# A change to a kernel

A Trainium2 kernel in raw Bass. Each change is traced through the code before it is run; then its result is given, and at the end why.

## The kernel

This version passes the check below.

~~~python
from contextlib import ExitStack
import concourse.bass as bass
import concourse.mybir as mybir
import numpy as np
F32 = mybir.dt.float32
F32R = mybir.dt.float32r
I32 = mybir.dt.int32
ALU = mybir.AluOpType
ACT = mybir.ActivationFunctionType
F, D, P = 32, 64, 128
BATCH, BLK = 2048, 512
NBLK = BATCH // BLK
TB = BLK // P
DUO = 2 * D
NPAIR = F * (F - 1) // 2
NM = F // 2
GROUPS = list(range(F - 2, -1, -1))
DUOS = [(i, m) for i in GROUPS for m in sorted(range((i + 1) // 2, NM), reverse=i == 0)]
NDUO = len(DUOS)
NUNIT = NDUO // 2
NQUAD = NDUO // 4
QCH = 16
NCH = NQUAD // QCH
NGRP = len(GROUPS)
FIRST = {i: next(d for d, (g, _) in enumerate(DUOS) if g == i) for i in GROUPS}
LAST = {i: max(d for d, (g, _) in enumerate(DUOS) if g == i) for i in GROUPS}
LAST_UNIT = {m: max(d for d, (_, k) in enumerate(DUOS) if k == m) // 2 for m in range(NM)}
NROWS = 4
NWRAW = 2
NPROD = 4
NLEFT = 3
NTWICE = 3
LAG = 4
W_AHEAD = 3
W_PART = 4 * QCH
def pair_index(i, j):
    return i * F - i * (i + 1) // 2 + (j - i - 1)
def halves(d):
    i, m = DUOS[d]
    return [pair_index(i, j) if j > i else None for j in (2 * m, 2 * m + 1)]
EMPTY = [d for d in range(NDUO) if halves(d)[0] is None]
def quad_runs(n):
    runs = []
    for c, p in enumerate(h for d in range(4 * n, 4 * n + 4) for h in halves(d)):
        if p is None:
            continue
        if runs and runs[-1][0] + runs[-1][2] == c and runs[-1][1] + runs[-1][2] == p:
            runs[-1][2] += 1
        else:
            runs.append([c, p, 1])
    return [(c * D, p, k) for c, p, k in runs]
def quad_spans(n):
    spans = []
    for c, _, k in quad_runs(n):
        if spans and spans[-1][1] == c:
            spans[-1][1] = c + k * D
        else:
            spans.append([c, c + k * D])
    return spans
def z_row(d):
    return d // (4 * QCH), 32 * (d % 4) + 2 * (d // 4 % QCH)
def twice_slots():
    slots, place = {}, 0
    for i in GROUPS:
        slots[i] = place % NTWICE
        place += 2 if i in (8, 5) else 1
    return slots
SLOT = twice_slots()
def before_in_ring(slots, order, x):
    at = order.index(x)
    for k in range(at - 1, at - 1 - len(order), -1):
        if slots[order[k]] == slots[x]:
            return (0 if k >= 0 else -1), order[k]
def block_steps():
    before = {d: [] for d in range(NDUO)}
    at = 0
    for i in GROUPS[2:]:
        _, user = before_in_ring(SLOT, GROUPS, i)
        free = FIRST[min(i + 2, F - 2)] if user != i + 2 else FIRST[i + 1]
        if i % 2 == 1:
            at_lo = min(at + 4, FIRST[i])
            before[at_lo].append(("lo", i // 2, 0))
            free = max(free, min(at_lo + 4, FIRST[i]))
        at = max(at, free)
        before[at].append(("f", i, 0))
        if i % 2 == 0 and i > 0:
            before[at].append(("x", i // 2 - 1, 0))
    for at, kind, v in ((4, "x", NM - 1), (6, "lo", NM - 1), (8, "f", F - 2), (8, "x", NM - 2),
                        (11, "lo", NM - 2), (13, "f", F - 3)):
        before[FIRST[0] + at].append((kind, v, 1))
    steps = []
    for d in range(NDUO):
        steps += before[d] + [("left", d, 0)]
        n, rest = divmod(d - 3 - LAG, 4)
        if rest == 0:
            steps.append(("sum", n % NQUAD, 0 if n >= 0 else -1))
    return steps
PROLOGUE = [("x", NM - 1, 0), ("lo", NM - 1, 0), ("f", F - 2, 0),
            ("x", NM - 2, 0), ("lo", NM - 2, 0), ("f", F - 3, 0)]
STEPS = block_steps()
def steps_of(first, last):
    steps = [s for s in STEPS if not (first and s[2] < 0) and not (last and s[2] > 0)]
    if last:
        steps += [(kind, v, 0) for kind, v, o in STEPS if o < 0]
    return (PROLOGUE if first else []) + steps
F_COUNT = {i: F - 1 - i for i in GROUPS}
X_COUNT = {m: NM - m for m in range(NM)}
def wait(engine, semaphore, value):
    if not isinstance(value, int) or value > 0:
        engine.wait_ge(semaphore, value)
def over_blocks(engine, body):
    body(0, True, False)
    with engine.Fori(1, NBLK - 1) as b:
        body(b, False, False)
    body(NBLK - 1, False, True)
def build(nc, t):
    H1, H2 = t["W_top2"].shape
    ND = t["dense_ctx"].shape[1]
    K1, K2 = H1 // P, H2 // P
    tables = [t[f"tbl_{f}"] for f in range(F)]
    w_top1 = t["W_top1"]
    z_dram = nc.dram_tensor("z_dram", (NBLK, P, NCH, BLK), F32, kind="Internal").ap()
    w1_dram = nc.dram_tensor("w1_dram", (P, NCH, H1), F32, kind="Internal").ap()
    with ExitStack() as ctx:
        sb = lambda name, shape, dt=F32: ctx.enter_context(nc.sbuf_tensor(name, shape, dt))
        ps = lambda name, shape: ctx.enter_context(nc.psum_tensor(name, shape, F32))
        sem = lambda name: ctx.enter_context(nc.semaphore(name))
        ident = sb("ident", [P, P])
        pick = sb("pick", [P, 64])
        w_raw = sb("w_raw", [P, NWRAW, 4 * DUO])
        xT = sb("xT", [P, NM, BLK])
        x_parts = sb("x_parts", [P, 2, BLK], F32R)
        x_twice = sb("x_twice", [P, NTWICE, 2, BLK], F32R)
        rows = sb("rows", [P, NROWS, TB, 2, D])
        prod = sb("prod", [P, NPROD, 2, BLK])
        z_out = sb("z_out", [P, BLK])
        ids_now = sb("ids_now", [P, TB, F], I32)
        with nc.sbuf_tensor("w_split_a", [P, W_PART, DUO], F32R) as w_a, \
                nc.sbuf_tensor("w_split_b", [P, NDUO - W_PART, DUO], F32R) as w_b:
            pass
        w1 = sb("w1", [P, NCH, H1])
        w2 = sb("w2", [P, K1, H2])
        w1d = sb("w1d", [ND, H1])
        w3 = sb("w3", [P, K2])
        b1 = sb("b1", [P, K1])
        b2 = sb("b2", [P, K2])
        dense = sb("dense", [P, BATCH // P, ND])
        zT = [sb(f"zT{b}", [P, NCH, BLK]) for b in range(NBLK)]
        h1T = sb("h1T", [P, 2, K1, BLK])
        h2T = sb("h2T", [P, 2, K2, BLK])
        denseT = sb("denseT", [ND, BATCH])
        y_sb = sb("y_sb", [1, BATCH])
        N_TOP_IN = 7
        def w_cols(d, a, e):
            part, d = (w_a, d) if d < W_PART else (w_b, d - W_PART)
            return part[:, :, :].rearrange("p d c -> p (d c)")[:, DUO * d + a:DUO * d + e]
        left = ps("left", [P, 2 * NLEFT, BLK])
        z_ps = ps("z_ps", [P, BLK])
        x_ps = ps("x_ps", [P, BLK])
        h1_ps, h2_ps, y_ps, d_ps = left[:, 0:2, :], left[:, 2:4, :], left[0:1, 4, :], x_ps[0:ND, :]
        ids_loaded = sem("ids_loaded")
        const_set = sem("const_set")
        consts = sem("consts")
        w_zeroed = sem("w_zeroed")
        rows_loaded = [sem(f"rows_loaded{r}") for r in range(NROWS)]
        w_loaded = [sem(f"w_loaded{r}") for r in range(NWRAW)]
        w_hi = sem("w_hi")
        w_ready = sem("w_ready")
        pairs_begun = sem("pairs_begun")
        x_in_psum = sem("x_in_psum")
        x_ready = sem("x_ready")
        x_hi = sem("x_hi")
        x_lo = sem("x_lo")
        f_ready = sem("f_ready")
        left_done = sem("left_done")
        prod_ready = sem("prod_ready")
        sum_done = sem("sum_done")
        z_copied = sem("z_copied")
        z_stored = sem("z_stored")
        w1_moved = sem("w1_moved")
        top_in = sem("top_in")
        zT_in = [sem(f"zT_in{b}") for b in range(NBLK)]
        d_in_psum = sem("d_in_psum")
        d_ready = sem("d_ready")
        h1_in_psum = sem("h1_in_psum")
        h1_ready = sem("h1_ready")
        h2_in_psum = sem("h2_in_psum")
        h2_ready = sem("h2_ready")
        y_in_psum = sem("y_in_psum")
        y_ready = sem("y_ready")
        y_out = sem("y_out")
        block = ctx.enter_context(nc.Block())
        @block.sync
        def _(sp):
            def store_z(b, c):
                sp.wait_ge(z_copied, NCH * b + c + 1)
                sp.dma_start(z_dram[b, :, c, :], z_out[:, :]).then_inc(z_stored, 16)
            for n in range(NQUAD):
                if n >= NWRAW:
                    sp.wait_ge(w_ready, n - NWRAW + 1)
                for c, p, k in quad_runs(n):
                    for half in (0, D):
                        sp.dma_start(w_raw[half:half + D, n % NWRAW, c:c + k * D].rearrange("d (p e) -> d p e", e=D),
                                     t["L0_rec_W"][p:p + k, :, :].rearrange("p d e -> d p e")).then_inc(w_loaded[n % NWRAW], 16)
                if n % QCH == 8 and n > QCH:
                    store_z(0, n // QCH - 1)
            store_z(0, NCH - 1)
            sp.wait_ge(w_zeroed, 1)
            zeros = w_cols(EMPTY[0], 0, D)[0:8, :].bitcast(F32)
            for c in range(NCH):
                for d in range(4 * QCH * c, 4 * QCH * (c + 1)):
                    _, r = z_row(d)
                    lower, upper = halves(d)
                    if lower is None:
                        sp.dma_start(w1_dram[r, c, :].rearrange("(a n) -> a n", n=D), zeros).then_inc(w1_moved, 16)
                        sp.dma_start(w1_dram[r + 1:r + 2, c, :], w_top1[upper:upper + 1, :]).then_inc(w1_moved, 16)
                    else:
                        sp.dma_start(w1_dram[r:r + 2, c, :], w_top1[lower:lower + 2, :]).then_inc(w1_moved, 16)
                store_z(1, c)
            with sp.Fori(2, NBLK - 1) as b:
                for c in range(NCH):
                    store_z(b, c)
            store_z(NBLK - 1, 0)
            sp.wait_ge(left_done, NDUO * (NBLK - 1) + W_PART)
            sp.wait_ge(w1_moved, 16 * (NDUO + len(EMPTY)))
            sp.wait_ge(z_stored, 16 * NCH * (NBLK - 1))
            sp.dma_start(w1[:, :, :], w1_dram[:, :, :]).then_inc(top_in, 16)
            sp.dma_start(w2[:, :, :], t["W_top2"].rearrange("(k p) n -> p k n", p=P)).then_inc(top_in, 16)
            sp.dma_start(w1d[:, :], w_top1[NPAIR:NPAIR + ND, :]).then_inc(top_in, 16)
            sp.dma_start(dense[:, :, :], t["dense_ctx"].rearrange("(t p) k -> p t k", p=P)).then_inc(top_in, 16)
            sp.dma_start(b1[:, :], t["b_top1"].rearrange("(k p) -> p k", p=P), allow_slow_non_contiguous=True).then_inc(top_in, 16)
            sp.dma_start(b2[:, :], t["b_top2"].rearrange("(k p) -> p k", p=P), allow_slow_non_contiguous=True).then_inc(top_in, 16)
            sp.dma_start(w3[:, :], t["W_top3"].rearrange("(k p) o -> p (k o)", p=P), allow_slow_non_contiguous=True).then_inc(top_in, 16)
            for b in range(2):
                sp.dma_start(zT[b][:, :, :], z_dram[b, :, :, :]).then_inc(zT_in[b], 16)
            for c in range(1, NCH - 1):
                store_z(NBLK - 1, c)
            sp.wait_ge(left_done, NDUO * NBLK)
            for b in range(2, NBLK - 1):
                sp.dma_start(zT[b][:, :, :], z_dram[b, :, :, :]).then_inc(zT_in[b], 16)
            store_z(NBLK - 1, NCH - 1)
            sp.wait_ge(z_stored, 16 * NCH * NBLK)
            sp.dma_start(zT[NBLK - 1][:, :, :], z_dram[NBLK - 1, :, :, :]).then_inc(zT_in[NBLK - 1], 16)
            sp.wait_ge(y_ready, NBLK)
            sp.dma_start(t["y"].rearrange("b o -> o b"), y_sb[:, :]).then_inc(y_out, 16)
            sp.wait_ge(y_out, 16)
        @block.gpsimd
        def _(pool):
            nc.gpsimd.memset(ident[:, :], 0.0).then_inc(const_set, 1)
            nc.gpsimd.memset(pick[:, :], 0.0).then_inc(const_set, 1)
            pool.wait_ge(const_set, 2)
            nc.gpsimd.affine_select(out=ident[:, :], in_=ident[:, :], compare_op=ALU.not_equal, fill=1.0,
                                    base=0, pattern=[[-1, P]], channel_multiplier=1).then_inc(consts, 1)
            pool.wait_ge(consts, 1)
            nc.gpsimd.memset(pick[0:D, 30:31], 1.0).then_inc(consts, 1)
            pool.wait_ge(consts, 2)
            nc.gpsimd.memset(pick[D:P, 31:32], 1.0).then_inc(consts, 1)
            ids = t["ids"].rearrange("(t p) f -> p t f", p=P)
            def body(b):
                for r in range(NROWS):
                    wait(pool, rows_loaded[r], 16 * 2 * TB * (NM // NROWS) * b)
                pool.dma_start(ids_now[:, :, :], ids[:, bass.ds(b * TB, TB), :]).then_inc(ids_loaded, 16)
                pool.wait_ge(ids_loaded, 16 * b + 16)
                for s in range(NM):
                    m = NM - 1 - s
                    r = s % NROWS
                    wait(pool, x_in_psum, NM * b + s - NROWS + 1)
                    pool.sem_inc(pairs_begun, 1)
                    for f in (2 * m + 1, 2 * m):
                        for k in range(TB):
                            pool.indirect_dma_start(
                                rows[:, r, k, f % 2, :], None, tables[f],
                                bass.IndirectOffsetOnAxis(ap=ids_now[:, k, f:f + 1], axis=0),
                            ).then_inc(rows_loaded[r], 16)
            body(0)
            with pool.Fori(1, NBLK) as b:
                body(b)
        @block.scalar
        def _(act):
            def split_w(n):
                loads = sum(2 * len(quad_runs(k)) for k in range(n % NWRAW, n + 1, NWRAW))
                act.wait_ge(w_loaded[n % NWRAW], 16 * loads)
                for a, e in quad_spans(n):
                    last = nc.scalar.activation(w_cols(4 * n, a, e), w_raw[:, n % NWRAW, a:e], ACT.Copy)
                last.then_inc(w_hi, 1)
            def body(b0, first, final):
                w_next = 0
                for kind, v, o in steps_of(first, final):
                    b = b0 + o
                    if first and kind == "left" and v % 4 == 0:
                        while w_next < min(NQUAD, v // 4 + W_AHEAD):
                            split_w(w_next)
                            w_next += 1
                    if kind == "x":
                        wait(act, x_in_psum, NM * b + X_COUNT[v])
                        wait(act, prod_ready, NUNIT * b - NUNIT + LAST_UNIT[v] + 1)
                        nc.scalar.activation(xT[:, v, :], x_ps[:, :], ACT.Copy).then_inc(x_ready, 1)
                        wait(act, f_ready, NGRP * b + F_COUNT.get(2 * v + 2, 0))
                        nc.scalar.activation(x_parts[:, 0, :], x_ps[:, :], ACT.Copy).then_inc(x_hi, 1)
                    if kind == "f":
                        wait(act, x_lo, NM * b + X_COUNT[v // 2])
                        ob, user = before_in_ring(SLOT, GROUPS, v)
                        wait(act, left_done, NDUO * (b + ob) + LAST[user] + 1)
                        parts = x_parts[D * (v % 2):D * (v % 2) + D, :, :]
                        nc.scalar.activation(x_twice[0:D, SLOT[v], :, :], parts, ACT.Copy)
                        nc.scalar.activation(x_twice[D:P, SLOT[v], :, :], parts, ACT.Copy).then_inc(f_ready, 1)
                    if kind == "sum" and v % QCH == QCH - 1:
                        c = v // QCH
                        wait(act, sum_done, NQUAD * b + v + 1)
                        wait(act, z_stored, 16 * (NCH * b + c))
                        nc.scalar.activation(z_out[:, :], z_ps[:, :], ACT.Copy).then_inc(z_copied, 1)
            over_blocks(act, body)
            for b in range(NBLK):
                act.wait_ge(d_in_psum, b + 1)
                nc.scalar.activation(denseT[:, b * BLK:(b + 1) * BLK], d_ps, ACT.Copy).then_inc(d_ready, 1)
            act.wait_ge(top_in, 16 * N_TOP_IN)
            for b in range(NBLK):
                for q in range(K1):
                    act.wait_ge(h1_in_psum, K1 * b + q + 1)
                    if b >= 2:
                        act.wait_ge(h2_in_psum, K2 * (b - 1))
                    nc.scalar.activation(h1T[:, b % 2, q, :], h1_ps[:, (K1 * b + q) % 2, :], ACT.Relu,
                                         bias=b1[:, q:q + 1]).then_inc(h1_ready, 1)
                for q in range(K2):
                    act.wait_ge(h2_in_psum, K2 * b + q + 1)
                    if b >= 2:
                        act.wait_ge(y_in_psum, b - 1)
                    nc.scalar.activation(h2T[:, b % 2, q, :], h2_ps[:, (K2 * b + q) % 2, :], ACT.Relu,
                                         bias=b2[:, q:q + 1]).then_inc(h2_ready, 1)
                act.wait_ge(y_in_psum, b + 1)
                nc.scalar.activation(y_sb[:, b * BLK:(b + 1) * BLK], y_ps, ACT.Copy).then_inc(y_ready, 1)
        @block.vector
        def _(dve):
            for d in EMPTY:
                last = nc.vector.memset(w_cols(d, 0, D).bitcast(F32), 0.0)
            last.then_inc(w_zeroed, 1)
            def split_w(n):
                dve.wait_ge(w_hi, n + 1)
                for a, e in quad_spans(n):
                    cols = w_cols(4 * n, a, e)[D:P, :]
                    last = nc.vector.tensor_tensor(cols, w_raw[D:P, n % NWRAW, a:e], cols, ALU.subtract)
                last.then_inc(w_ready, 1)
            def body(b0, first, final):
                w_next = 0
                for kind, v, o in steps_of(first, final):
                    b = b0 + o
                    if first and kind == "left" and v % 4 == 0:
                        while w_next < min(NQUAD, v // 4 + W_AHEAD):
                            split_w(w_next)
                            w_next += 1
                    if kind == "lo":
                        wait(dve, x_hi, NM * b + X_COUNT[v])
                        nc.vector.tensor_tensor(x_parts[:, 1, :], x_ps[:, :], x_parts[:, 0, :],
                                                ALU.subtract).then_inc(x_lo, 1)
                    if kind == "left" and v % 2 == 1:
                        u = v // 2
                        m0, m1 = DUOS[v - 1][1], DUOS[v][1]
                        wait(dve, left_done, NDUO * b + v + 1)
                        wait(dve, x_ready, NM * b + X_COUNT[min(m0, m1)])
                        wait(dve, sum_done, NQUAD * b + (u - NPROD) // 2 + 1)
                        if m0 == m1:
                            other = xT[:, m0:m0 + 1, :].to_broadcast([P, 2, BLK])
                        else:
                            step = m1 - m0
                            other = xT[:, m0:m1 + 1:step, :] if step > 0 else xT[:, m0:m1 - 1 if m1 else None:step, :]
                        nc.vector.tensor_tensor(prod[:, u % NPROD, :, :], left[:, 2 * (u % NLEFT):2 * (u % NLEFT) + 2, :],
                                                other, ALU.mult).then_inc(prod_ready, 1)
            over_blocks(dve, body)
        @block.tensor
        def _(pe):
            pe.wait_ge(consts, 3)
            def body(b0, first, final):
                for kind, v, o in steps_of(first, final):
                    b = b0 + o
                    if kind == "x":
                        s = NM - 1 - v
                        wait(pe, rows_loaded[s % NROWS], 16 * 2 * TB * (NM // NROWS * b + s // NROWS + 1))
                        wait(pe, x_ready, NM * b + X_COUNT[v] - 1)
                        wait(pe, x_lo, NM * b + X_COUNT[v] - 1)
                        for k in range(TB):
                            both = rows[:, s % NROWS, k, :, :].rearrange("p f d -> p (f d)")
                            last = nc.tensor.transpose(x_ps[:, k * P:(k + 1) * P], both, ident[:, :])
                        last.then_inc(x_in_psum, 1)
                    if kind == "left":
                        i, u = DUOS[v][0], v // 2
                        if v == FIRST[i]:
                            wait(pe, f_ready, NGRP * b + F_COUNT[i])
                        if first and v % 4 == 0:
                            pe.wait_ge(w_ready, v // 4 + 1)
                        if v % 2 == 0:
                            ob, user = before_in_ring([k % NLEFT for k in range(NUNIT)], list(range(NUNIT)), u)
                            wait(pe, prod_ready, NUNIT * (b + ob) + user + 1)
                        place = 2 * (u % NLEFT) + v % 2
                        for part in range(2):
                            last = nc.tensor.matmul(left[:, place, :], w_cols(v, 0, DUO),
                                                    x_twice[:, SLOT[i], part, :], start=part == 0, stop=part == 1)
                        last.then_inc(left_done, 1)
                    if kind == "sum":
                        wait(pe, prod_ready, NUNIT * b + 2 * v + 2)
                        k = v % QCH
                        if k == 0:
                            wait(pe, z_copied, NCH * b + v // QCH)
                        for q in range(4):
                            last = nc.tensor.matmul(z_ps[32 * q:32 * q + 32, :], pick[:, 30 - 2 * k:62 - 2 * k],
                                                    prod[:, (2 * v + q // 2) % NPROD, q % 2, :],
                                                    start=k == 0, stop=k == QCH - 1)
                        last.then_inc(sum_done, 1)
            over_blocks(pe, body)
            pe.wait_ge(top_in, 16 * N_TOP_IN)
            for b in range(NBLK):
                if b:
                    pe.wait_ge(d_ready, b)
                for k in range(TB):
                    last = nc.tensor.transpose(d_ps[:, k * P:(k + 1) * P], dense[:, TB * b + k, :], ident[:, :])
                last.then_inc(d_in_psum, 1)
            pe.wait_ge(d_ready, NBLK)
            for b in range(NBLK):
                pe.wait_ge(zT_in[b], 16)
                for q in range(K1):
                    n = K1 * b + q
                    if n >= 2:
                        pe.wait_ge(h1_ready, n - 1)
                    for c in range(NCH):
                        nc.tensor.matmul(h1_ps[:, n % 2, :], w1[:, c, q * P:(q + 1) * P], zT[b][:, c, :],
                                         start=c == 0, stop=False)
                    nc.tensor.matmul(h1_ps[:, n % 2, :], w1d[:, q * P:(q + 1) * P], denseT[:, b * BLK:(b + 1) * BLK],
                                     start=False, stop=True).then_inc(h1_in_psum, 1)
                pe.wait_ge(h1_ready, K1 * (b + 1))
                for q in range(K2):
                    n = K2 * b + q
                    if n >= 2:
                        pe.wait_ge(h2_ready, n - 1)
                    for c in range(K1):
                        last = nc.tensor.matmul(h2_ps[:, n % 2, :], w2[:, c, q * P:(q + 1) * P], h1T[:, b % 2, c, :],
                                                start=c == 0, stop=c == K1 - 1)
                    last.then_inc(h2_in_psum, 1)
                pe.wait_ge(h2_ready, K2 * (b + 1))
                if b:
                    pe.wait_ge(y_ready, b)
                for c in range(K2):
                    last = nc.tensor.matmul(y_ps, w3[:, c:c + 1], h2T[:, b % 2, c, :], start=c == 0, stop=c == K2 - 1)
                last.then_inc(y_in_psum, 1)
def kernel(**inputs):
    import concourse.bacc as bacc
    from concourse.bass_utils import run_bass_kernel_spmd
    nc = bacc.Bacc("TRN2", target_bir_lowering=False, num_devices=1)
    arrays, tensors = {}, {}
    for name, value in inputs.items():
        a = np.ascontiguousarray(value)
        arrays[f"in_{name}"] = a
        tensors[name] = nc.dram_tensor(f"in_{name}", a.shape, mybir.dt.from_np(a.dtype), kind="ExternalInput").ap()
    tensors["y"] = nc.dram_tensor("out_y", (BATCH, 1), F32, kind="ExternalOutput").ap()
    build(nc, tensors)
    result = run_bass_kernel_spmd(nc, [arrays], core_ids=[0])
    return result.results[0]["out_y"]
~~~

## The check

Each version is built for the chip and then run in the instruction-level simulator with its race detector on. The run must end, and the outputs must be finite and agree with the reference within bounds. A version can fail by a data race, a semaphore race, a deadlock, NaN or inf, wrong values, a read of memory that it has not written, or a refusal by the build. The simulator fills memory that was never written with NaN and refuses most reads of bytes that still belong to an earlier tile. The race detector takes semaphore waits and drains, with what follows from them, as order. Queue order serves between TensorE's matmuls and transposes, except in the row-tile case below; on another engine it does not order a compute instruction's write after an earlier compute instruction's read, whatever the distance. It also counts as data races, when nothing orders them, two engines on one PSUM bank and 32-partition quadrant, reads included; two matmuls from different row tiles of one tiling mode into one bank and quadrant; and two Pool instructions in which different Q7 cores both read or both write the same 16 partitions, the cores being counted from each operand's start partition. A wait on an engine's compute instruction covers its earlier compute instructions. Most reads of SBUF or PSUM bytes last written under another tensor's name are refused, padding included.

## Change 1, to the kernel above

~~~diff
--- before.py
+++ after.py
@@ -32,16 +32,19 @@
 NTWICE = 3
 LAG = 4
 W_AHEAD = 3
-W_PART = 4 * QCH
+W_PART = 3 * 4 * QCH
+W_VECTOR = 32
+F_VECTOR = 22
 def pair_index(i, j):
     return i * F - i * (i + 1) // 2 + (j - i - 1)
 def halves(d):
     i, m = DUOS[d]
     return [pair_index(i, j) if j > i else None for j in (2 * m, 2 * m + 1)]
 EMPTY = [d for d in range(NDUO) if halves(d)[0] is None]
-def quad_runs(n):
+def loads(n):
+    order = sorted(range(4 * n, 4 * n + 4), key=lambda d: DUOS[d][1]) if DUOS[4 * n][0] == 0 else range(4 * n, 4 * n + 4)
     runs = []
-    for c, p in enumerate(h for d in range(4 * n, 4 * n + 4) for h in halves(d)):
+    for c, p in enumerate(h for d in order for h in halves(d)):
         if p is None:
             continue
         if runs and runs[-1][0] + runs[-1][2] == c and runs[-1][1] + runs[-1][2] == p:
@@ -49,13 +52,16 @@
         else:
             runs.append([c, p, 1])
     return [(c * D, p, k) for c, p, k in runs]
-def quad_spans(n):
+def pieces(n):
+    if DUOS[4 * n][0] == 0:
+        return [(DUO * k + D * (halves(4 * n + k)[0] is None), DUO * (3 - k) + D * (halves(4 * n + k)[0] is None),
+                 DUO - D * (halves(4 * n + k)[0] is None)) for k in range(4)]
     spans = []
-    for c, _, k in quad_runs(n):
-        if spans and spans[-1][1] == c:
-            spans[-1][1] = c + k * D
+    for c, _, k in loads(n):
+        if spans and spans[-1][0] + spans[-1][2] == c:
+            spans[-1][2] += k * D
         else:
-            spans.append([c, c + k * D])
+            spans.append([c, c, k * D])
     return spans
 def z_row(d):
     return d // (4 * QCH), 32 * (d % 4) + 2 * (d // 4 % QCH)
@@ -103,8 +109,11 @@
     if last:
         steps += [(kind, v, 0) for kind, v, o in STEPS if o < 0]
     return (PROLOGUE if first else []) + steps
+F_UPPER = {m: max(0, min(F - 1 - F_VECTOR, F - 1 - (2 * m + 2))) for m in range(NM)}
 F_COUNT = {i: F - 1 - i for i in GROUPS}
 X_COUNT = {m: NM - m for m in range(NM)}
+X_AT = {v: sum(k == "left" for k, _, _ in STEPS[:at]) for at, (kind, v, o) in enumerate(STEPS) if (kind, o) == ("x", 0)}
+TOP_STEPS = [(1, 0), (1, 1), (2, 0), (1, 2), (2, 1), (3, 0), (1, 3), (2, 2), (3, 1), (2, 3), (3, 2), (3, 3)]
 def wait(engine, semaphore, value):
     if not isinstance(value, int) or value > 0:
         engine.wait_ge(semaphore, value)
@@ -121,6 +130,8 @@
     w_top1 = t["W_top1"]
     z_dram = nc.dram_tensor("z_dram", (NBLK, P, NCH, BLK), F32, kind="Internal").ap()
     w1_dram = nc.dram_tensor("w1_dram", (P, NCH, H1), F32, kind="Internal").ap()
+    dense_dram = nc.dram_tensor("dense_dram", (ND, NBLK, BLK), F32, kind="Internal").ap()
+    assert ND == len(EMPTY)
     with ExitStack() as ctx:
         sb = lambda name, shape, dt=F32: ctx.enter_context(nc.sbuf_tensor(name, shape, dt))
         ps = lambda name, shape: ctx.enter_context(nc.psum_tensor(name, shape, F32))
@@ -140,24 +151,25 @@
             pass
         w1 = sb("w1", [P, NCH, H1])
         w2 = sb("w2", [P, K1, H2])
-        w1d = sb("w1d", [ND, H1])
         w3 = sb("w3", [P, K2])
         b1 = sb("b1", [P, K1])
         b2 = sb("b2", [P, K2])
-        dense = sb("dense", [P, BATCH // P, ND])
-        zT = [sb(f"zT{b}", [P, NCH, BLK]) for b in range(NBLK)]
+        zT = sb("zT", [P, NBLK, NCH, BLK])
         h1T = sb("h1T", [P, 2, K1, BLK])
         h2T = sb("h2T", [P, 2, K2, BLK])
-        denseT = sb("denseT", [ND, BATCH])
         y_sb = sb("y_sb", [1, BATCH])
-        N_TOP_IN = 7
+        N_TOP_IN = 5
         def w_cols(d, a, e):
             part, d = (w_a, d) if d < W_PART else (w_b, d - W_PART)
             return part[:, :, :].rearrange("p d c -> p (d c)")[:, DUO * d + a:DUO * d + e]
         left = ps("left", [P, 2 * NLEFT, BLK])
         z_ps = ps("z_ps", [P, BLK])
         x_ps = ps("x_ps", [P, BLK])
-        h1_ps, h2_ps, y_ps, d_ps = left[:, 0:2, :], left[:, 2:4, :], left[0:1, 4, :], x_ps[0:ND, :]
+        h1_ps, h2_ps, y_ps = left[:, 0:2, :], left[:, 2:4, :], left[0:1, 4, :]
+        dense = z_out[:, 0:BATCH // P * ND].rearrange("p (t k) -> p t k", k=ND)
+        dense_ps = left[0:ND, 0:NBLK, :]
+        denseT = prod[0:ND, 2:4, :, :].rearrange("k a b n -> k (a b) n")
+        first_ids_loaded = sem("first_ids_loaded")
         ids_loaded = sem("ids_loaded")
         const_set = sem("const_set")
         consts = sem("consts")
@@ -180,8 +192,12 @@
         w1_moved = sem("w1_moved")
         top_in = sem("top_in")
         zT_in = [sem(f"zT_in{b}") for b in range(NBLK)]
-        d_in_psum = sem("d_in_psum")
-        d_ready = sem("d_ready")
+        dense_in = sem("dense_in")
+        dense_in_psum = sem("dense_in_psum")
+        denseT_ready = sem("denseT_ready")
+        dense_stored = sem("dense_stored")
+        dense_rows_in = sem("dense_rows_in")
+        f_upper = sem("f_upper")
         h1_in_psum = sem("h1_in_psum")
         h1_ready = sem("h1_ready")
         h2_in_psum = sem("h2_in_psum")
@@ -195,24 +211,28 @@
             def store_z(b, c):
                 sp.wait_ge(z_copied, NCH * b + c + 1)
                 sp.dma_start(z_dram[b, :, c, :], z_out[:, :]).then_inc(z_stored, 16)
+            sp.dma_start(ids_now[:, :, :], t["ids"].rearrange("(t p) f -> p t f", p=P)[:, 0:TB, :]).then_inc(first_ids_loaded, 16)
+            sp.dma_start(dense[:, :, :], t["dense_ctx"].rearrange("(t p) k -> p t k", p=P)).then_inc(dense_in, 16)
             for n in range(NQUAD):
+                if n == NWRAW:
+                    sp.wait_ge(denseT_ready, 1)
+                    sp.dma_start(dense_dram[:, :, :], denseT).then_inc(dense_stored, 16)
                 if n >= NWRAW:
                     sp.wait_ge(w_ready, n - NWRAW + 1)
-                for c, p, k in quad_runs(n):
+                for c, p, k in loads(n):
                     for half in (0, D):
                         sp.dma_start(w_raw[half:half + D, n % NWRAW, c:c + k * D].rearrange("d (p e) -> d p e", e=D),
                                      t["L0_rec_W"][p:p + k, :, :].rearrange("p d e -> d p e")).then_inc(w_loaded[n % NWRAW], 16)
                 if n % QCH == 8 and n > QCH:
                     store_z(0, n // QCH - 1)
             store_z(0, NCH - 1)
-            sp.wait_ge(w_zeroed, 1)
-            zeros = w_cols(EMPTY[0], 0, D)[0:8, :].bitcast(F32)
             for c in range(NCH):
                 for d in range(4 * QCH * c, 4 * QCH * (c + 1)):
                     _, r = z_row(d)
                     lower, upper = halves(d)
                     if lower is None:
-                        sp.dma_start(w1_dram[r, c, :].rearrange("(a n) -> a n", n=D), zeros).then_inc(w1_moved, 16)
+                        k = NPAIR + EMPTY.index(d)
+                        sp.dma_start(w1_dram[r:r + 1, c, :], w_top1[k:k + 1, :]).then_inc(w1_moved, 16)
                         sp.dma_start(w1_dram[r + 1:r + 2, c, :], w_top1[upper:upper + 1, :]).then_inc(w1_moved, 16)
                     else:
                         sp.dma_start(w1_dram[r:r + 2, c, :], w_top1[lower:lower + 2, :]).then_inc(w1_moved, 16)
@@ -220,27 +240,31 @@
             with sp.Fori(2, NBLK - 1) as b:
                 for c in range(NCH):
                     store_z(b, c)
-            store_z(NBLK - 1, 0)
+            for c in range(NCH - 1):
+                store_z(NBLK - 1, c)
             sp.wait_ge(left_done, NDUO * (NBLK - 1) + W_PART)
             sp.wait_ge(w1_moved, 16 * (NDUO + len(EMPTY)))
             sp.wait_ge(z_stored, 16 * NCH * (NBLK - 1))
+            sp.wait_ge(dense_stored, 16)
             sp.dma_start(w1[:, :, :], w1_dram[:, :, :]).then_inc(top_in, 16)
+            for b in range(NBLK - 1):
+                sp.dma_start(zT[:, b, :, :], z_dram[b, :, :, :]).then_inc(zT_in[b], 16)
             sp.dma_start(w2[:, :, :], t["W_top2"].rearrange("(k p) n -> p k n", p=P)).then_inc(top_in, 16)
-            sp.dma_start(w1d[:, :], w_top1[NPAIR:NPAIR + ND, :]).then_inc(top_in, 16)
-            sp.dma_start(dense[:, :, :], t["dense_ctx"].rearrange("(t p) k -> p t k", p=P)).then_inc(top_in, 16)
             sp.dma_start(b1[:, :], t["b_top1"].rearrange("(k p) -> p k", p=P), allow_slow_non_contiguous=True).then_inc(top_in, 16)
             sp.dma_start(b2[:, :], t["b_top2"].rearrange("(k p) -> p k", p=P), allow_slow_non_contiguous=True).then_inc(top_in, 16)
             sp.dma_start(w3[:, :], t["W_top3"].rearrange("(k p) o -> p (k o)", p=P), allow_slow_non_contiguous=True).then_inc(top_in, 16)
-            for b in range(2):
-                sp.dma_start(zT[b][:, :, :], z_dram[b, :, :, :]).then_inc(zT_in[b], 16)
-            for c in range(1, NCH - 1):
-                store_z(NBLK - 1, c)
-            sp.wait_ge(left_done, NDUO * NBLK)
-            for b in range(2, NBLK - 1):
-                sp.dma_start(zT[b][:, :, :], z_dram[b, :, :, :]).then_inc(zT_in[b], 16)
+            def dense_rows(b, e):
+                for k, d in enumerate(EMPTY):
+                    c, r = z_row(d)
+                    sp.dma_start(zT[r:r + 1, b:e, c, :], dense_dram[k:k + 1, b:e, :]).then_inc(dense_rows_in, 16)
+            for b in range(NBLK - 1):
+                sp.wait_ge(zT_in[b], 16)
+            dense_rows(0, NBLK - 1)
             store_z(NBLK - 1, NCH - 1)
             sp.wait_ge(z_stored, 16 * NCH * NBLK)
-            sp.dma_start(zT[NBLK - 1][:, :, :], z_dram[NBLK - 1, :, :, :]).then_inc(zT_in[NBLK - 1], 16)
+            sp.dma_start(zT[:, NBLK - 1, :, :], z_dram[NBLK - 1, :, :, :]).then_inc(zT_in[NBLK - 1], 16)
+            sp.wait_ge(zT_in[NBLK - 1], 16)
+            dense_rows(NBLK - 1, NBLK)
             sp.wait_ge(y_ready, NBLK)
             sp.dma_start(t["y"].rearrange("b o -> o b"), y_sb[:, :]).then_inc(y_out, 16)
             sp.wait_ge(y_out, 16)
@@ -256,14 +280,29 @@
             pool.wait_ge(consts, 2)
             nc.gpsimd.memset(pick[D:P, 31:32], 1.0).then_inc(consts, 1)
             ids = t["ids"].rearrange("(t p) f -> p t f", p=P)
-            def body(b):
-                for r in range(NROWS):
-                    wait(pool, rows_loaded[r], 16 * 2 * TB * (NM // NROWS) * b)
-                pool.dma_start(ids_now[:, :, :], ids[:, bass.ds(b * TB, TB), :]).then_inc(ids_loaded, 16)
-                pool.wait_ge(ids_loaded, 16 * b + 16)
+            def split_w(n):
+                pool.wait_ge(w_ready, n)
+                pool.wait_ge(w_hi, n + 1)
+                for to, at, k in pieces(n):
+                    cols = w_cols(4 * n, to, to + k)[D:P, :]
+                    last = nc.gpsimd.tensor_tensor(cols, w_raw[D:P, n % NWRAW, at:at + k], cols, ALU.subtract)
+                last.then_inc(w_ready, 1)
+            def body(b, first):
+                w_next = W_VECTOR
+                if not first:
+                    for r in range(NROWS):
+                        pool.wait_ge(rows_loaded[r], 16 * 2 * TB * (NM // NROWS) * b)
+                    pool.dma_start(ids_now[:, :, :], ids[:, bass.ds(b * TB, TB), :]).then_inc(ids_loaded, 16)
+                    pool.wait_ge(ids_loaded, 16 * b)
+                else:
+                    pool.wait_ge(first_ids_loaded, 16)
                 for s in range(NM):
                     m = NM - 1 - s
                     r = s % NROWS
+                    if first and s >= NROWS:
+                        while w_next < (X_AT.get(m + NROWS, 0) - 1) // 4 + W_AHEAD:
+                            split_w(w_next)
+                            w_next += 1
                     wait(pool, x_in_psum, NM * b + s - NROWS + 1)
                     pool.sem_inc(pairs_begun, 1)
                     for f in (2 * m + 1, 2 * m):
@@ -272,16 +311,19 @@
                                 rows[:, r, k, f % 2, :], None, tables[f],
                                 bass.IndirectOffsetOnAxis(ap=ids_now[:, k, f:f + 1], axis=0),
                             ).then_inc(rows_loaded[r], 16)
-            body(0)
+                while first and w_next < NQUAD:
+                    split_w(w_next)
+                    w_next += 1
+            body(0, True)
             with pool.Fori(1, NBLK) as b:
-                body(b)
+                body(b, False)
         @block.scalar
         def _(act):
             def split_w(n):
-                loads = sum(2 * len(quad_runs(k)) for k in range(n % NWRAW, n + 1, NWRAW))
-                act.wait_ge(w_loaded[n % NWRAW], 16 * loads)
-                for a, e in quad_spans(n):
-                    last = nc.scalar.activation(w_cols(4 * n, a, e), w_raw[:, n % NWRAW, a:e], ACT.Copy)
+                count = sum(2 * len(loads(k)) for k in range(n % NWRAW, n + 1, NWRAW))
+                act.wait_ge(w_loaded[n % NWRAW], 16 * count)
+                for to, at, k in pieces(n):
+                    last = nc.scalar.activation(w_cols(4 * n, to, to + k), w_raw[:, n % NWRAW, at:at + k], ACT.Copy)
                 last.then_inc(w_hi, 1)
             def body(b0, first, final):
                 w_next = 0
@@ -296,39 +338,44 @@
                         wait(act, prod_ready, NUNIT * b - NUNIT + LAST_UNIT[v] + 1)
                         nc.scalar.activation(xT[:, v, :], x_ps[:, :], ACT.Copy).then_inc(x_ready, 1)
                         wait(act, f_ready, NGRP * b + F_COUNT.get(2 * v + 2, 0))
+                        wait(act, f_upper, (F - 1 - F_VECTOR) * b + F_UPPER[v])
                         nc.scalar.activation(x_parts[:, 0, :], x_ps[:, :], ACT.Copy).then_inc(x_hi, 1)
                     if kind == "f":
                         wait(act, x_lo, NM * b + X_COUNT[v // 2])
                         ob, user = before_in_ring(SLOT, GROUPS, v)
                         wait(act, left_done, NDUO * (b + ob) + LAST[user] + 1)
                         parts = x_parts[D * (v % 2):D * (v % 2) + D, :, :]
-                        nc.scalar.activation(x_twice[0:D, SLOT[v], :, :], parts, ACT.Copy)
-                        nc.scalar.activation(x_twice[D:P, SLOT[v], :, :], parts, ACT.Copy).then_inc(f_ready, 1)
+                        last = nc.scalar.activation(x_twice[0:D, SLOT[v], :, :], parts, ACT.Copy)
+                        if v < F_VECTOR:
+                            last = nc.scalar.activation(x_twice[D:P, SLOT[v], :, :], parts, ACT.Copy)
+                        last.then_inc(f_ready, 1)
                     if kind == "sum" and v % QCH == QCH - 1:
                         c = v // QCH
                         wait(act, sum_done, NQUAD * b + v + 1)
                         wait(act, z_stored, 16 * (NCH * b + c))
                         nc.scalar.activation(z_out[:, :], z_ps[:, :], ACT.Copy).then_inc(z_copied, 1)
+            act.wait_ge(dense_in_psum, 1)
+            nc.scalar.activation(denseT, dense_ps, ACT.Copy).then_inc(denseT_ready, 1)
             over_blocks(act, body)
-            for b in range(NBLK):
-                act.wait_ge(d_in_psum, b + 1)
-                nc.scalar.activation(denseT[:, b * BLK:(b + 1) * BLK], d_ps, ACT.Copy).then_inc(d_ready, 1)
             act.wait_ge(top_in, 16 * N_TOP_IN)
-            for b in range(NBLK):
-                for q in range(K1):
-                    act.wait_ge(h1_in_psum, K1 * b + q + 1)
-                    if b >= 2:
-                        act.wait_ge(h2_in_psum, K2 * (b - 1))
-                    nc.scalar.activation(h1T[:, b % 2, q, :], h1_ps[:, (K1 * b + q) % 2, :], ACT.Relu,
-                                         bias=b1[:, q:q + 1]).then_inc(h1_ready, 1)
-                for q in range(K2):
-                    act.wait_ge(h2_in_psum, K2 * b + q + 1)
-                    if b >= 2:
-                        act.wait_ge(y_in_psum, b - 1)
-                    nc.scalar.activation(h2T[:, b % 2, q, :], h2_ps[:, (K2 * b + q) % 2, :], ACT.Relu,
-                                         bias=b2[:, q:q + 1]).then_inc(h2_ready, 1)
-                act.wait_ge(y_in_psum, b + 1)
-                nc.scalar.activation(y_sb[:, b * BLK:(b + 1) * BLK], y_ps, ACT.Copy).then_inc(y_ready, 1)
+            for layer, b in TOP_STEPS:
+                if layer == 1:
+                    for q in range(K1):
+                        act.wait_ge(h1_in_psum, K1 * b + q + 1)
+                        if b >= 2:
+                            act.wait_ge(h2_in_psum, K2 * (b - 1))
+                        nc.scalar.activation(h1T[:, b % 2, q, :], h1_ps[:, (K1 * b + q) % 2, :], ACT.Relu,
+                                             bias=b1[:, q:q + 1]).then_inc(h1_ready, 1)
+                if layer == 2:
+                    for q in range(K2):
+                        act.wait_ge(h2_in_psum, K2 * b + q + 1)
+                        if b >= 2:
+                            act.wait_ge(y_in_psum, b - 1)
+                        nc.scalar.activation(h2T[:, b % 2, q, :], h2_ps[:, (K2 * b + q) % 2, :], ACT.Relu,
+                                             bias=b2[:, q:q + 1]).then_inc(h2_ready, 1)
+                if layer == 3:
+                    act.wait_ge(y_in_psum, b + 1)
+                    nc.scalar.activation(y_sb[:, b * BLK:(b + 1) * BLK], y_ps, ACT.Copy).then_inc(y_ready, 1)
         @block.vector
         def _(dve):
             for d in EMPTY:
@@ -336,20 +383,28 @@
             last.then_inc(w_zeroed, 1)
             def split_w(n):
                 dve.wait_ge(w_hi, n + 1)
-                for a, e in quad_spans(n):
-                    cols = w_cols(4 * n, a, e)[D:P, :]
-                    last = nc.vector.tensor_tensor(cols, w_raw[D:P, n % NWRAW, a:e], cols, ALU.subtract)
+                for to, at, k in pieces(n):
+                    cols = w_cols(4 * n, to, to + k)[D:P, :]
+                    last = nc.vector.tensor_tensor(cols, w_raw[D:P, n % NWRAW, at:at + k], cols, ALU.subtract)
                 last.then_inc(w_ready, 1)
             def body(b0, first, final):
                 w_next = 0
                 for kind, v, o in steps_of(first, final):
                     b = b0 + o
                     if first and kind == "left" and v % 4 == 0:
-                        while w_next < min(NQUAD, v // 4 + W_AHEAD):
+                        while w_next < min(W_VECTOR, v // 4 + W_AHEAD):
                             split_w(w_next)
                             w_next += 1
+                    if kind == "f" and v >= F_VECTOR:
+                        wait(dve, x_hi, NM * b + X_COUNT[v // 2])
+                        wait(dve, x_lo, NM * b + X_COUNT[v // 2])
+                        ob, user = before_in_ring(SLOT, GROUPS, v)
+                        wait(dve, left_done, NDUO * (b + ob) + LAST[user] + 1)
+                        nc.vector.tensor_copy(x_twice[D:P, SLOT[v], :, :],
+                                              x_parts[D * (v % 2):D * (v % 2) + D, :, :]).then_inc(f_upper, 1)
                     if kind == "lo":
                         wait(dve, x_hi, NM * b + X_COUNT[v])
+                        wait(dve, f_upper, (F - 1 - F_VECTOR) * b + F_UPPER[v])
                         nc.vector.tensor_tensor(x_parts[:, 1, :], x_ps[:, :], x_parts[:, 0, :],
                                                 ALU.subtract).then_inc(x_lo, 1)
                     if kind == "left" and v % 2 == 1:
@@ -357,6 +412,8 @@
                         m0, m1 = DUOS[v - 1][1], DUOS[v][1]
                         wait(dve, left_done, NDUO * b + v + 1)
                         wait(dve, x_ready, NM * b + X_COUNT[min(m0, m1)])
+                        if first and u == 2:
+                            dve.wait_ge(dense_stored, 16)
                         wait(dve, sum_done, NQUAD * b + (u - NPROD) // 2 + 1)
                         if m0 == m1:
                             other = xT[:, m0:m0 + 1, :].to_broadcast([P, 2, BLK])
@@ -385,6 +442,8 @@
                         i, u = DUOS[v][0], v // 2
                         if v == FIRST[i]:
                             wait(pe, f_ready, NGRP * b + F_COUNT[i])
+                            if i >= F_VECTOR:
+                                wait(pe, f_upper, (F - 1 - F_VECTOR) * b + F_COUNT[i])
                         if first and v % 4 == 0:
                             pe.wait_ge(w_ready, v // 4 + 1)
                         if v % 2 == 0:
@@ -405,41 +464,41 @@
                                                     prod[:, (2 * v + q // 2) % NPROD, q % 2, :],
                                                     start=k == 0, stop=k == QCH - 1)
                         last.then_inc(sum_done, 1)
+            pe.wait_ge(dense_in, 16)
+            for k in range(BATCH // P):
+                last = nc.tensor.transpose(dense_ps[:, k // TB, k % TB * P:(k % TB + 1) * P], dense[:, k, :], ident[:, :])
+            last.then_inc(dense_in_psum, 1)
+            pe.wait_ge(denseT_ready, 1)
             over_blocks(pe, body)
             pe.wait_ge(top_in, 16 * N_TOP_IN)
-            for b in range(NBLK):
-                if b:
-                    pe.wait_ge(d_ready, b)
-                for k in range(TB):
-                    last = nc.tensor.transpose(d_ps[:, k * P:(k + 1) * P], dense[:, TB * b + k, :], ident[:, :])
-                last.then_inc(d_in_psum, 1)
-            pe.wait_ge(d_ready, NBLK)
-            for b in range(NBLK):
-                pe.wait_ge(zT_in[b], 16)
-                for q in range(K1):
-                    n = K1 * b + q
-                    if n >= 2:
-                        pe.wait_ge(h1_ready, n - 1)
-                    for c in range(NCH):
-                        nc.tensor.matmul(h1_ps[:, n % 2, :], w1[:, c, q * P:(q + 1) * P], zT[b][:, c, :],
-                                         start=c == 0, stop=False)
-                    nc.tensor.matmul(h1_ps[:, n % 2, :], w1d[:, q * P:(q + 1) * P], denseT[:, b * BLK:(b + 1) * BLK],
-                                     start=False, stop=True).then_inc(h1_in_psum, 1)
-                pe.wait_ge(h1_ready, K1 * (b + 1))
-                for q in range(K2):
-                    n = K2 * b + q
-                    if n >= 2:
-                        pe.wait_ge(h2_ready, n - 1)
-                    for c in range(K1):
-                        last = nc.tensor.matmul(h2_ps[:, n % 2, :], w2[:, c, q * P:(q + 1) * P], h1T[:, b % 2, c, :],
-                                                start=c == 0, stop=c == K1 - 1)
-                    last.then_inc(h2_in_psum, 1)
-                pe.wait_ge(h2_ready, K2 * (b + 1))
-                if b:
-                    pe.wait_ge(y_ready, b)
-                for c in range(K2):
-                    last = nc.tensor.matmul(y_ps, w3[:, c:c + 1], h2T[:, b % 2, c, :], start=c == 0, stop=c == K2 - 1)
-                last.then_inc(y_in_psum, 1)
+            for layer, b in TOP_STEPS:
+                if layer == 1:
+                    pe.wait_ge(dense_rows_in, 16 * ND * (2 if b == NBLK - 1 else 1))
+                    for q in range(K1):
+                        n = K1 * b + q
+                        if n >= 2:
+                            pe.wait_ge(h1_ready, n - 1)
+                        for c in range(NCH):
+                            last = nc.tensor.matmul(h1_ps[:, n % 2, :], w1[:, c, q * P:(q + 1) * P], zT[:, b, c, :],
+                                                    start=c == 0, stop=c == NCH - 1)
+                        last.then_inc(h1_in_psum, 1)
+                if layer == 2:
+                    pe.wait_ge(h1_ready, K1 * (b + 1))
+                    for q in range(K2):
+                        n = K2 * b + q
+                        if n >= 2:
+                            pe.wait_ge(h2_ready, n - 1)
+                        for c in range(K1):
+                            last = nc.tensor.matmul(h2_ps[:, n % 2, :], w2[:, c, q * P:(q + 1) * P], h1T[:, b % 2, c, :],
+                                                    start=c == 0, stop=c == K1 - 1)
+                        last.then_inc(h2_in_psum, 1)
+                if layer == 3:
+                    pe.wait_ge(h2_ready, K2 * (b + 1))
+                    if b:
+                        pe.wait_ge(y_ready, b)
+                    for c in range(K2):
+                        last = nc.tensor.matmul(y_ps, w3[:, c:c + 1], h2T[:, b % 2, c, :], start=c == 0, stop=c == K2 - 1)
+                    last.then_inc(y_in_psum, 1)
 def kernel(**inputs):
     import concourse.bacc as bacc
     from concourse.bass_utils import run_bass_kernel_spmd
~~~

### Trace

1. Hunks in order.
 - Constants: `W_PART` becomes 192; `W_VECTOR = 32` and `F_VECTOR = 22` are new.
 - `loads`/`pieces` replace `quad_runs`/`quad_spans`; each quad of group 0 is loaded in ascending m.
 - `F_UPPER`, `X_AT` and `TOP_STEPS` are new tables.
 - Buffers: `dense_dram` is new, `w1d` and the old dense buffers go, `zT` is one tensor, `dense` aliases `z_out`, `dense_ps` aliases `left`, `denseT` aliases `prod`.
 - SP: first ids load, dense load and store, dense weight rows in place of zeros, `dense_rows`, reordered tail loads.
 - Pool: `split_w` for quads 32 to 63.
 - ACT: upper half of f only for v < 22, one dense copy, `TOP_STEPS`.
 - DVE: splits only quads 0 to 31, upper half of f for v >= 22, a `dense_stored` wait.
 - PE: `f_upper` wait, dense transposes first, `TOP_STEPS`.

2. Sizes. Group i has 16-(i+1)//2 duos. Group 0 has 16, and pairs (1,2) to (29,30) give 2*(15+...+1) = 240. So NDUO=256, NQUAD=64, NCH=4 and `FIRST[0]`=240. EMPTY has one duo per even i, 16 in all. The new assert needs ND=16; the input's shape is not printed, so that stays open but is plainly intended.

3. Does `pieces` match `loads` for group 0? Quads 60 to 63 are group 0, with m descending inside each quad. Quad 63 has m=3,2,1,0; sorted, the raw columns hold m=0,1,2,3, and the run is (64, pair 0, 7). Piece k reads `DUO * (3 - k)`. For k=3 (m=0) that is to=448, at=64, length 64. It matches. Quad 60 is one run of eight.

4. Space. `w_a` is 192*512 B = 96 KiB, and `w_b` takes the rest of the same 128 KiB. The tail's `w1` and `zT` lie over the front of that region. SP waits for `left_done` 3*256+192 before the tail loads, so all `w_a` reads are past if the tail tensors fit in 96 KiB. With H1=512 (which the former zeros' 8*64 implies) `w1` is 8 KiB, `zT` 32, `h1T` 16 and `y_sb` 8, so the big ones fit.

5. Is `w_zeroed`, now waited by nobody, a hole? The memsets precede every DVE split on the DVE queue. PE waits `w_ready` >= 1, a later DVE instruction, and that wait covers the earlier ones. Closed.

6. `w_ready` now has two writers. DVE brings it to 32. Pool's `pool.wait_ge(w_ready, n)` with n=32 comes before its first increment, so the increments form a chain and no wait can be met by a different one.

7. Dense path. `dense_in` precedes the PE transposes into `left` banks 0 to 3. ACT copies them after `dense_in_psum` into prod slots 2 and 3, and PE waits `denseT_ready` before any left matmul. DVE first writes slot 2 at u=2 and waits `dense_stored`. ACT's first write of `z_out` follows its own wait on `dense_in_psum`, so the transposes' reads are done. Closed.

8. The f halves. i=30..22 is 9 increments per block, which equals F-1-F_VECTOR. `F_UPPER[14]`=1 and `F_UPPER[15]`=0, so `x_parts` is overwritten only after the DVE reads of the preceding pair. PE waits both `f_ready` and `f_upper` at FIRST. DVE's `tensor_copy` has one SBUF input and an SBUF output, which is legal. Closed.

9. Pool legality: SBUF operands only, all starting at partition 64, so the Q7 cores keep their own partitions from one instruction to the next. No PSUM operand.

10. Can Pool's splits block the gathers? For s=4 to 15 the loop runs while `w_next < (X_AT.get(m + NROWS, 0) - 1) // 4 + W_AHEAD`. At s=15 this looks at X_AT[4], the x step attached to group 10. It is at most FIRST[10]=110, so the bound is at most 27+3=30, under 32. No split runs among the gathers. After s=15, Pool runs `while first and w_next < NQUAD: split_w(w_next)` for 32 to 63, all before `with pool.Fori(1, NBLK)`. Block 1's gathers therefore come after `split_w(63)`.

11. What does `split_w(63)` need? `pool.wait_ge(w_hi, n + 1)`, so w_hi >= 64. ACT raises `w_hi` at left steps with v%4==0 through `while w_next < min(NQUAD, v // 4 + W_AHEAD)`. At v=240 the bound is 63, so quads up to 62 are split. At v=244 it is 61+3=64, and quad 63 is split there.

12. What precedes left 244 in ACT's stream? `block_steps` appends `(4, "x", NM - 1)` to `before[FIRST[0] + at]`, that is before[244] with o=1. `steps += before[d] + [("left", d, 0)]` places it ahead of left 244. `steps_of(True, False)` drops only negative o, so block 0 keeps it.

13. ACT at that step has b=1 and v=15: `wait(act, x_in_psum, NM * b + X_COUNT[v])` = 16+1 = 17. Block 0 gives 16. The 17th comes from PE's x step with b=1 and s=0, which waits `rows_loaded[0]` >= 128*(4*1+0+1) = 640. Block 0's gathers give 4*128 = 512. The next 128 are issued only in Pool's Fori, b=1, s=0.

14. Is there another way out? Pool stands at w_hi >= 64; ACT, the only writer of `w_hi`, stands at x_in_psum >= 17; PE stands at rows_loaded[0] >= 640; Pool, the only writer of `rows_loaded`, is the first in the ring. In the former code Pool waited on no split and DVE did all of them, so the ring did not exist. No wait depends on timing. The ring closes on every schedule.

15. Remaining places. `TOP_STEPS` uses the same order on PE and ACT; layer 1 of b=2 comes after layer 2 of b=0, and its `h2_in_psum` wait is then met. `dense_rows` waits for `zT_in` before overwriting rows. None of this is reached.

16. Weighing. The earlier regions close, apart from the unprinted ND. Certain on every schedule is the ring at the end of block 0: Pool's split of quad 63 waits for ACT, ACT waits for block 1's first transposed pair, and that pair waits for Pool. The forecast is a deadlock.

Verdict before the run: it deadlocks (chance of passing: 4 in 100).

### Result

The version failed with a data race.

~~~text
RaceCondition: Serialization hazard (Pool instruction with Q7 core 4 reading SBUF partitions 64-79 then Pool instruction with Q7 core 0 reading SBUF partitions 64-79): the earlier instruction completes at semaphore $108 >= 512 and engine Pool has only waited for $108 >= 384 when the current instruction issues; two Q7 cores both reading, or both writing, the same 16 SBUF partitions at the same time can corrupt data and hang the Pool engine (seen on trn2 hardware). Make the Pool engine wait for the earlier instruction's completion before it issues the current one.
Earlier instruction:
I-1066 :  PL DMACopy out=[dt.float32@rows_set+1920:[[2048, 128], [1, 64]]] in=[dt.float32@in_tbl_0_set:[[64, 1250], [1, 64]], dt.int32@ids_now_set+96:[[128, 128], [1, 1]], R[Pool_last_index_1064]] queue=qPoolDynamic mode=Copy oob_is_err=True cce_op=AluOpType.bypass single_packet=False ant_dge_precooked=False  update:S[rows_loaded3]+=16
Current instruction:
I-1069 :  PL TensorTensor wait:S[w_hi]>=33 out=[dt.float32r@w_split_a_set+1589248:[[24576, 64], [1, 512]]] in=[dt.float32@w_raw_set+65536:[[1024, 64], [1, 512]], dt.float32r@w_split_a_set+1589248:[[24576, 64], [1, 512]]] op=AluOpType.subtract  update:S[w_ready]++1
~~~

## Trying a fix

I-1066 is a gather of s=15: rows_loaded3 reaches 512 there, and core 4 reads ids_now on partitions 64-79. I-1069 is split_w(32); its operands start at 64, so core 0 reads them. Pool last waited x_in_psum 12, hence 384. The new splits also meet block 1's gathers unordered. Pool must wait for all four rows_loaded at 512 before splitting and for w_ready 64 afterwards; waits only at this boundary keep the gathers overlapped. The mixed loop's bound stays below 32. Two further faults: steps 10 to 14's ring, opened by W_AHEAD = 4, which moves quad 63 to left 240; and dense_rows_in, whose second batch can fill PE's count of 256, so SP must wait for the first batch.

~~~diff
--- before.py
+++ after.py
@@ -32,5 +32,5 @@
 NTWICE = 3
 LAG = 4
-W_AHEAD = 3
+W_AHEAD = 4
 W_PART = 3 * 4 * QCH
 W_VECTOR = 32
@@ -265,4 +265,5 @@
             sp.dma_start(zT[:, NBLK - 1, :, :], z_dram[NBLK - 1, :, :, :]).then_inc(zT_in[NBLK - 1], 16)
             sp.wait_ge(zT_in[NBLK - 1], 16)
+            sp.wait_ge(dense_rows_in, 16 * ND)
             dense_rows(NBLK - 1, NBLK)
             sp.wait_ge(y_ready, NBLK)
@@ -312,8 +313,12 @@
                                 bass.IndirectOffsetOnAxis(ap=ids_now[:, k, f:f + 1], axis=0),
                             ).then_inc(rows_loaded[r], 16)
+                if first:
+                    for r in range(NROWS):
+                        pool.wait_ge(rows_loaded[r], 16 * 2 * TB * (NM // NROWS))
                 while first and w_next < NQUAD:
                     split_w(w_next)
                     w_next += 1
             body(0, True)
+            pool.wait_ge(w_ready, NQUAD)
             with pool.Fori(1, NBLK) as b:
                 body(b, False)
~~~

All block 0 gathers finish before core 0 reads partitions 64-79, and all splits finish before the next gathers. ACT now raises w_hi to 64 at left 240, ahead of the next block's x at 244, so Pool's new wait can end. Quad n+3 needs only readiness through n+1, so the larger lead makes no ring with NWRAW at 2. The dense batches are ordered. No space is added; an unseen fault in the large change remains the main risk. Chance of passing: 82 in 100.

The patched version passed the check.

The pass confirms the three hunks together, under the check and not on a chip; none was tested alone. The patch cures the race. "Pool last waited x_in_psum 12" is false: `split_w(32)` then waits `w_ready` 32 and `w_hi` 33, which prove no more for slot 3. Given up is overlap of Pool's splits with gathers. Giving DVE all the splits would mend the race and the ring too.

## Why change 1 failed

The deciding rule comes from the check and from the message: where different Q7 cores both read the same 16 partitions, with cores counted from each operand's start partition, the second Pool instruction must wait for the first one's completion. Before the change Pool issued no subtract, and DVE did all the splits, so no operand starting at partition 64 was read on Pool beside the gathers. The hazard is real on trn2, so a run on a chip could also get corrupt data or a hung Pool engine.

The trace in hindsight. Step 9 went wrong: "all starting at partition 64, so the Q7 cores keep their own partitions from one instruction to the next". That compares the subtracts only with one another. The check's sentence on operand start partitions, set beside a subtract and the gather before it, would have shown the fault.

Steps 10 to 14 hold on recount. That deadlock was not reached, because the race stopped the run first. The patched version does not have it: with `W_AHEAD = 4` ACT splits quad 63 before it stops for block 1's first pair.

Step 15 closed too early. Both `dense_rows` calls raise one `dense_rows_in`, and in the failing version SP issues the second batch without waiting for the first. The second batch's increments are ordered neither after PE's wait nor after the increments it counts. No run reached this. Step 16's "The earlier regions close" repeats the misses of steps 9 and 15.

To carry over. When compute instructions are added to the Pool queue beside indirect gathers, work out which Q7 core reads or writes each 16 partitions from every operand's start partition, the gather's index tile included. Where two different cores both read, or both write, the same 16 partitions, find the wait or explicit drain by which Pool covers the earlier instruction's completion, whichever of the two comes first.
